# A change to a kernel

A Trainium2 kernel in raw Bass. Each change is traced through the code before it is run; then its result is given, and at the end why.

## The inputs

From the reference program:

~~~python
kernel_name = 'mk_hybrid_d1_jaxref_r8_9cba43'
~~~

The reference program's inputs, by name, type and shape:

~~~text
L0_attn_a_x: float32 [32, 256, 128]
L0_attn_a_Wq: float32 [128, 128]
L0_attn_a_Wk: float32 [128, 128]
L0_attn_a_Wv: float32 [128, 128]
L0_attn_a_Walpha: float32 [128, 16]
L0_attn_a_Wbeta: float32 [128, 16]
L0_attn_a_A_log: float32 [16]
L0_attn_a_dt_bias: float32 [16]
L0_attn_a_Wgate: float32 [128, 128]
L0_attn_a_Wout: float32 [128, 128]
L0_attn_a_rms_w: float32 [8]
L0_attn_b_W_qkv: float32 [128, 384]
L0_attn_b_W_q_lsr: float32 [16, 8, 32]
L0_attn_b_W_k_lsr: float32 [16, 8, 32]
L0_attn_b_lsr_core: float32 [16, 32]
L0_attn_b_W_o: float32 [128, 128]
L0_ffn_Wg: float32 [128, 8]
L0_ffn_W1: float32 [8, 128, 512]
L0_ffn_b1: float32 [8, 512]
L0_ffn_W2: float32 [8, 512, 128]
L0_ffn_b2: float32 [8, 128]
~~~

## The kernel

This version passes the check below. Parts that the changes do not touch are left out, as marked.

~~~python
import math
from contextlib import ExitStack
import concourse.bass as bass
from concourse import mybir
F32 = mybir.dt.float32
F16 = mybir.dt.float16
BF16 = mybir.dt.bfloat16
ALU = mybir.AluOpType
ACT = mybir.ActivationFunctionType
AX_X = mybir.AxisListType.X
P = 128
E = 128
H = 16
D = E // H
B = 32
T = 256
# ... lines 17 to 75 left out
def scan(nc, ctx, A, ident, head_ones, bank):
    with ExitStack() as tmp:
        def sb(name, shape, dt=F32):
            return tmp.enter_context(nc.sbuf_tensor(name, shape, dt))
        def sem(name):
            return ctx.enter_context(nc.semaphore(name))
# ... lines 82 to 84 left out
        one = sb("one", [P, 1])
# ... lines 86 to 466 left out
        def _(dve):
# ... lines 468 to 473 left out
            def prep(name, i, p):
# ... lines 475 to 482 left out
                def hl(x):
# ... lines 484 to 577 left out
            def chunk(i, p):
# ... lines 579 to 589 left out
                for t in range(TC):
# ... lines 591 to 599 left out
                    v.tensor_tensor(prod[p][:, t, :, 0:D].rearrange("p (h i) j -> p h i j", h=HL), hij(prev),
                                    kabS[p][:, 32 * t:32 * t + 32].rearrange("p (h j) -> p h j", h=HL).unsqueeze(2)
                                    .to_broadcast([P, HL, D, D]), ALU.mult).then_inc(chain, 1)
# ... lines 603 to 607 left out
                    v.tensor_tensor(hij(outer[:, :]),
                                    delta[:, :].rearrange("p (h i) -> p h i", h=HL).unsqueeze(3)
                                    .to_broadcast([P, HL, D, D]), kt, ALU.mult).then_inc(chain, 1)
# ... lines 611 to 620 left out
NX = 8
F = 512
FC = F // P
NT = B * T // P
BS = 256
BR = BS // P
NB = 2 * NT // BR + NX
NS = NB * BS
NA = NS // P
TQ = 8
AHEAD = 4
ROUND = 1.5 * 2.0 ** 23
CB = B * T // BS
SPLIT = 8.0
BODY = 4
HSPLIT = 4.0
class Experts:
    def __init__(self, sb, sem):
# ... lines 639 to 645 stand in the diff
        self.gates = [sb(f"gates{k}", [P, NT]) for k in range(2)]
        self.wgate = sb("w_router", [P, NX])
        self.b1 = sb("b1_cols", [P, NX, FC])
        self.b2 = sb("b2_rows", [P, NX, P])
        self.b2_parts = sb("b2_parts", [3, NX, P], F16)
        self.ones3 = sb("ones3", [3, P], F16)
        self.before = sb("before", [P, P], F16)
        self.all16 = sb("all16", [P, P], F16)
        self.expert_m8 = sb("expert_m8", [P, NX])
        self.block_row = sb("block_row", [P, NB])
# ... lines 656 to 658 left out
        self.slot_tile = sb("slot_tile", [P, NA], F16)
        self.nth = sb("nth", [P, 2 * NT])
        self.row = sb("row", [P, 1])
def setup_experts(nc, ctx, tmp, block, A, X, ident, bank):
    def sb(name, shape, dt=F32):
        return tmp.enter_context(nc.sbuf_tensor(name, shape, dt))
    def sem(name):
        return ctx.enter_context(nc.semaphore(name))
# ... lines 667 to 673 left out
    split, b2_kept, small_in, b2_in, high, low, masked, iotas, copied, turned = (
        sem(n) for n in ("b2_split", "b2_kept", "small_in", "b2_in", "high", "low", "masked", "iotas", "copied", "turned"))
    @block.sync
    def _(sp):
        sp.dma_start(X.wgate[:, :], A["Wg"]).then_inc(small_in, 16)
        sp.dma_start(biases[:, :], A["b1"].rearrange("e (c p) -> (e c) p", c=FC)).then_inc(small_in, 16)
# ... lines 680 to 683 left out
        for k in range(3):
            sp.wait_ge(split, 1 + 2 * k + 1)
            sp.dma_start(X.b2_parts[k:k + 1, :, :].rearrange("o e d -> o (e d)"), b2_part[k][:, :]).then_inc(b2_kept, 16)
        sp.wait_ge(b2_kept, 16 * 3)
    @block.tensor
    def _(pe):
        pe.wait_ge(small_in, 16 * 2)
        n = NX * FC
        nc.tensor.transpose(bank[5][:, 0:n], biases[:, :], ident[0:n, 0:n]).then_inc(turned, 1)
    @block.gpsimd
    def _(pool):
# ... lines 695 to 710 left out
    def _(act):
# ... lines 712 to 714 left out
        for k, w in enumerate((X.w1, X.w2)):
            act.wait_ge(raw_in[k], 16)
            nc.scalar.activation(w[0][:, :, :, :].rearrange("p e c d -> p (e c d)"),
                                 raw[k][:, :, :].rearrange("p e f -> p (e f)"), ACT.Copy,
                                 scale=2.0 ** SPLIT).then_inc(high, 1)
    @block.vector
    def _(dve):
# ... lines 722 to 751 left out
def ffn(nc, ctx, A, X, ident, bank, name, src):
    with ExitStack() as tmp:
        def sb(n, shape, dt=F32):
            return tmp.enter_context(nc.sbuf_tensor(f"{name}_{n}", shape, dt))
        def sem(n):
            return own.get(f"{name}_{n}")
# ... lines 758 to 770 left out
        ce = sb("ce", [P, NX + 1])
        cnt, nb, bend, bstart, adj = (sb(n, [P, NX]) for n in ("cnt", "nb", "bend", "bstart", "adj"))
        over = sb("over", [P, NX, CB])
        past = sb("past", [P, NB, NX])
        blk = sb("blk", [P, NB])
        pos, tile, col = (sb(n, [P, 2, NT]) for n in ("pos", "tile", "col"))
        isb = [sb(f"isb{p}", [P, TQ, P], F16) for p in range(2)]
        isa = [sb(f"isa{p}", [P, TQ, 2, NA], F16) for p in range(2)]
        found = sb("found", [P, 2, NA])
        one, inverse, trow, held, tid, second, token = (sb(n, [P, NA]) for n in (
            "one", "inverse", "trow", "held", "tid", "second", "token"))
        tokeni = sb("tokeni", [P, NA], mybir.dt.int32)
        blki = sb("blki", [P, NB], mybir.dt.int32)
        xs = [sb(f"xs{p}", [P, BR, P]) for p in range(AHEAD)]
        xh, xl = ([sb(f"{n}{p}", [P, BS], F16) for p in range(2)] for n in ("xh", "xl"))
        h32 = [sb(f"h32_{p}", [P, FC, BS]) for p in range(2)]
        hh, hl = ([sb(f"{n}{p}", [P, FC, BS], F16) for p in range(2)] for n in ("hh", "hl"))
        ys = [sb(f"ys{p}", [P, BR, P]) for p in range(AHEAD)]
# ... lines 789 to 799 left out
        fetched = X.fetched
# ... lines 801 to 805 left out
        R = {n: k + 1 for k, n in enumerate(ROUTE)}
# ... lines 807 to 829 left out
        def expert(eng, regs, half, p):
            return eng.snap(regs[AHEAD * half + p], min_val=0, max_val=NX - 1)
        def back_by(i, p, n):
            return (i, p - n) if p >= n else (i - 1, p - n + AHEAD)
        def on_by(i, p, n):
            return (i, p + n) if p + n < AHEAD else (i + 1, p + n - AHEAD)
        def within(i, p, n):
            return not isinstance(i, int) or AHEAD * i + p + n < NB
        def last_group(i, p):
            return isinstance(i, int) and i == NG // 2 - 1 and p == 1
        def early(x):
            return isinstance(x, int) and x < 2
# ... lines 842 to 861 left out
            def fetch(j):
                for r in range(BR):
                    pool.indirect_dma_start(xs[j % AHEAD][:, r, :], None, A["normed"], bass.IndirectOffsetOnAxis(
                        ap=tokeni[:, BR * j + r:BR * j + r + 1], axis=0)).then_inc(fetched[j % AHEAD], 16)
# ... lines 866 to 893 left out
            def step(i, p):
                if not last_group(i, p):
                    turn_tokens(*((i, 1) if p == 0 else (i + 1, 0)))
                logits_of(i, p)
# ... lines 898 to 916 left out
            def turn(i, p):
                j, b = AHEAD * i + p, p % 2
                pe.wait_ge(fetched[p], 32 * (i + 1))
                if not early(j):
                    pe.wait_ge(x_low, j - 1)
                for r in range(BR):
                    ins = nc.tensor.transpose(ps_x[b][:, P * r:P * r + P], xs[p][:, r, :], ident[:, :])
                ins.then_inc(xT_ps, 1)
# ... lines 925 to 951 left out
            def step(i, p, half):
                up(i, p, expert(pe, regs, half, p))
                if p == AHEAD - 2 and within(i, 0, AHEAD):
                    load_experts(pe, regs, 1 - half, i + 1)
                if within(i, p, 2):
                    turn(*on_by(i, p, 2))
                if not (isinstance(i, int) and AHEAD * i + p < 1):
                    ii, pp = back_by(i, p, 1)
                    down(ii, pp, expert(pe, regs, half if p >= 1 else 1 - half, pp))
# ... lines 961 to 963 left out
        def _(act):
# ... lines 965 to 981 left out
            def step(i, p):
                if not last_group(i, p):
                    norm(*((i, 1) if p == 0 else (i + 1, 0)))
                copy(i, p)
# ... lines 986 to 988 left out
            def rows(i, p):
                act.wait_ge(onehots, 2 * i + p + 1)
                nc.scalar.activation(isa[p][:, :, 1, :], isa[p][:, :, 0, :], ACT.Copy, scale=X.row[:, :]).then_inc(rowed, 1)
# ... lines 992 to 994 left out
            def high(i, p):
                j, b = AHEAD * i + p, p % 2
                act.wait_ge(xT_ps, j + 1)
                if not early(j):
                    act.wait_ge(h_ps, FC * (j - 1))
                nc.scalar.activation(xh[b][:, :], bank[b][:, 0:BS], ACT.Copy).then_inc(x_high, 1)
            def relu(i, p, e):
                j, b = AHEAD * i + p, p % 2
                if not early(j):
                    act.wait_ge(h_low, 2 * (j - 1))
                for c in range(FC):
                    act.wait_ge(h_ps, FC * j + c // 2 * 2 + 2)
                    nc.scalar.activation(h32[b][:, c, :], bank[2 + 2 * b + c // 2][:, BS * (c % 2):BS * (c % 2) + BS],
                                         ACT.Relu, bias=X.b1[:, bass.ds(e, 1), c],
                                         scale=2.0 ** (HSPLIT - SPLIT)).then_inc(h_relu, 1)
            def high_half(i, p):
                j, b = AHEAD * i + p, p % 2
                act.wait_ge(h_relu, FC * j + FC)
                if not early(j):
                    act.wait_ge(y_ps, j - 1)
                nc.scalar.activation(hh[b][:, 2:4, :], h32[b][:, 2:4, :], ACT.Copy).then_inc(h_high1, 1)
# ... lines 1016 to 1018 left out
            def step(i, p, half):
                relu(i, p, expert(act, regs, half, p))
                high_half(i, p)
                if within(i, p, 2):
                    high(*on_by(i, p, 2))
                if p == AHEAD - 1 and within(i, 0, AHEAD):
                    load_experts(act, regs, 1 - half, i + 1)
            quads(act, step)
        @block.vector
        def _(dve):
# ... lines 1029 to 1057 left out
            def step(i, p):
                if not last_group(i, p):
                    measure(*((i, 1) if p == 0 else (i + 1, 0)))
                normalise(i, p)
                if not early(2 * i + p):
                    keep(i - 1, p)
# ... lines 1064 to 1067 left out
            def did(n, ins):
                ins.then_inc(route, 1)
                dve.wait_ge(route, R[n])
# ... lines 1071 to 1098 left out
            did("cnt", v.tensor_tensor(cnt[:, :], ce[:, 1:NX + 1], ce[:, 0:NX], ALU.subtract))
            did("over", v.tensor_tensor(over[:, :, :], cnt[:, :].unsqueeze(2).to_broadcast([P, NX, CB]),
                                        X.slot_row[:, :].unsqueeze(1).to_broadcast([P, NX, CB]), ALU.is_gt))
            did("nb", v.tensor_reduce(nb[:, :], over[:, :, :], AX_X, ALU.add))
            did("bend", v.tensor_tensor_scan(bend[:, :], X.onesrow[:, 0:NX], nb[:, :], 0.0, ALU.mult, ALU.add))
            did("bstart", v.tensor_tensor(bstart[:, :], bend[:, :], nb[:, :], ALU.subtract))
            did("adj", v.scalar_tensor_tensor(adj[:, :], bstart[:, :], float(BS), ce[:, 0:NX], ALU.mult, ALU.subtract))
# ... lines 1106 to 1127 left out
            did("blk", v.tensor_reduce(blk[:, :], past[:, :, :], AX_X, ALU.add))
            did("blki", v.tensor_scalar(blki[:, :], blk[:, :], NX - 1.0, None, ALU.min))
# ... lines 1130 to 1132 left out
            did("w2", v.tensor_tensor(g2[:, :], ex[:, :], g1[:, :], ALU.mult))
            dve.wait_ge(counted, 2 * NT // TQ)
            did("sums_kept", v.tensor_copy(found[:, :, :].rearrange("p a n -> p (a n)"), bank[5][:, 0:2 * NA]))
            n = found[:, 0, :]
            did("one", v.tensor_scalar(one[:, :], n, 1.0, None, ALU.max))
# ... lines 1138 to 1141 left out
            did("held", v.tensor_scalar(held[:, :], n, 0.5, None, ALU.is_gt))
# ... lines 1143 to 1147 left out
            did("token", v.tensor_copy(tokeni[:, :], token[:, :]))
            did("posi", v.tensor_copy(X.posi[:, :, :], pos[:, :, :]))
            regs = expert_registers(dve)
            def x_lo(i, p):
                j, b = AHEAD * i + p, p % 2
                dve.wait_ge(x_high, j + 1)
                v.tensor_tensor(xl[b][:, :], bank[b][:, 0:BS], xh[b][:, :], ALU.subtract).then_inc(x_low, 1)
            def h_split(i, p, c):
                j, b = AHEAD * i + p, p % 2
                if c == 0:
                    dve.wait_ge(h_relu, FC * j + 2)
                    if not early(j):
                        dve.wait_ge(y_ps, j - 1)
                    v.tensor_copy(hh[b][:, 0:2, :], h32[b][:, 0:2, :]).then_inc(h_high0, 1)
                    dve.wait_ge(h_high0, j + 1)
                else:
                    dve.wait_ge(h_high1, j + 1)
                v.tensor_tensor(hl[b][:, 2 * c:2 * c + 2, :], h32[b][:, 2 * c:2 * c + 2, :], hh[b][:, 2 * c:2 * c + 2, :],
                                ALU.subtract).then_inc(h_low, 1)
            def rows(i, p, e):
                j, b = AHEAD * i + p, p % 2
                dve.wait_ge(y_ps, j + 1)
                if not (isinstance(j, int) and j < AHEAD):
                    dve.wait_ge(kept[p], 16 * i)
                v.scalar_tensor_tensor(ys[p][:, :, :], bank[6 + b][:, 0:BS].rearrange("p (r d) -> p r d", d=P),
                                       2.0 ** (-HSPLIT - SPLIT), X.b2[:, bass.ds(e, 1), :].to_broadcast([P, BR, P]),
                                       ALU.mult, ALU.add).then_inc(ys_s, 1)
# ... lines 1175 to 1177 left out
            def step(i, p, half):
# ... lines 1179 to 1184 left out
                h_split(i, p, 1)
                if not (isinstance(j, int) and j < 1):
                    ii, pp = back_by(i, p, 1)
                    rows(ii, pp, expert(dve, regs, half if p >= 1 else 1 - half, pp))
            quads(dve, step)
# ... lines 1190 to 1200 stand in the diff
              "tile0", "tile1", "tile", "col", "past", "blk", "beyond", "place", "twin", "twin_pair", "more", "kept_pair", "pair_of",
              "past_first", "lo_of", "ramp_of", "start_of", "hi_done", "lo_done",
              "sums_kept", "one", "inverse", "row0", "row1", "row", "held", "id0", "id", "id_held", "empty", "firsts_kept", "moved", "moved_sum", "firsts_all", "filled",
              "token0", "token"]
def ffn_pairs(nc, ctx, A, X, ident, bank, name, dst):
    with ExitStack() as tmp:
        def sb(n, shape, dt=F32):
            return tmp.enter_context(nc.sbuf_tensor(f"{name}_{n}", shape, dt))
        def sem(n):
            return own.get(f"{name}_{n}")
# ... lines 1211 to 1225 left out
        ones_all = sb("ones_all", [P, NP2 * NT])
        pair_row = sb("pair_row", [P, NP2])
        pair_iota = sb("pair_iota", [P, NP2 + NBP], mybir.dt.int32)
        block_row = sb("block_row", [P, NBP])
        first_of = sb("first_of", [P, NX - 2])
        ce = sb("ce", [P, NP2 + 1])
        cnt, nb, bend, bstart, adj = (sb(n, [P, NP2]) for n in ("cnt", "nb", "bend", "bstart", "adj"))
        past = sb("past", [P, NBP, NP2])
        past_first = sb("past_first", [P, NBP, NX - 2])
        place, more = (sb(n, [P, SPARE]) for n in ("place", "more"))
        twin, moved = (sb(n, [P, SPARE, SPARE]) for n in ("twin", "moved"))
        first_row = sb("first_row", [P, NBP])
        blk, beyond, lo_of, ramp_of, start_of = (
            sb(n, [P, NBP]) for n in ("blk", "beyond", "lo_of", "ramp_of", "start_of"))
# ... lines 1240 to 1261 stand in the diff
        x_part = [sem(f"x_part{k}") for k in range(8)]
        x_in = sem("x_in")
        xn_kept = [sem(f"xn_kept{p}") for p in range(2)]
        fetched, scattered = X.row_fetched, X.row_scattered
        xt = A["rows"][:, 0:E]
        normt = A["rows"][:, E:2 * E].rearrange("(g q p) e -> g p q e", q=Q, p=P)
        gatet = A["rows"][:, 2 * E:2 * E + 2].rearrange("(t p) k -> p t k", p=P)
        outt = dst.rearrange("b t e -> (b t) e")
        NG = NT // Q
        block = tmp.enter_context(nc.Block())
        R = {n: k + 1 for k, n in enumerate(PAIR_ROUTE)}
        def pairs(eng, count, step):
            for p in range(2):
                step(0, p)
            with eng.Fori(1, count // 2 - 1) as i:
                for p in range(2):
# ... lines 1278 to 1310 stand in the diff
            return isinstance(x, int) and x < 2
        @block.sync
        def _(sp):
# ... lines 1314 to 1318 left out
                sp.wait_ge(x_part[k], 16)
                sp.sem_inc(x_in, NG // parts)
# ... lines 1321 to 1327 stand in the diff
            pool.memset(eps[:, :], LN_EPS).then_inc(eps_set, 1)
            pool.memset(ce[:, 0:1], 0.0).then_inc(eps_set, 1)
            pool.memset(ones_all[:, :], 1.0).then_inc(eps_set, 1)
            pool.iota(pair_iota[:, 0:NP2], pattern=[[1, NP2]], base=0, channel_multiplier=0).then_inc(eps_set, 1)
            pool.iota(pair_iota[:, NP2:], pattern=[[1, NBP]], base=0, channel_multiplier=0).then_inc(eps_set, 1)
# ... lines 1333 to 1354 stand in the diff
                g = 2 * i + p
                pe.wait_ge(xnr, g + 1)
                if not early(g):
# ... lines 1358 to 1371 left out
            def step(i, p):
                if not last_group(i, p):
                    turn_tokens(*((i, 1) if p == 0 else (i + 1, 0)))
                logits_of(i, p)
# ... lines 1376 to 1380 left out
            for k in range(NP2 // SB):
                mk = mask[:, SB * k:SB * k + SB, :].rearrange("p e t -> p (e t)")
                nc.tensor.matmul(bank[4 + k][:, 0:SB * NT], X.before[:, :], mk, start=True, stop=True).then_inc(sums, 1)
            def find(i, p):
# ... lines 1385 to 1450 stand in the diff
            act.wait_ge(eps_set, 5 + len(FIRST_OF))
            def norm(i, p):
                g = 2 * i + p
                act.wait_ge(aggr, g + 1)
                nc.scalar.activation(lnv[p][:, :], mv[p][:, :, 1], ACT.Ln, bias=eps[:, :]).then_inc(rstd_s, 1)
                act.wait_ge(rstd_s, 2 * g + 1)
                nc.scalar.activation(rstd[p][:, :], lnv[p][:, :], ACT.Exp, scale=-0.5).then_inc(rstd_s, 1)
            def copy(i, p):
# ... lines 1459 to 1462 left out
                nc.scalar.activation(xT[p][:, :], bank[6 * p][:, :], ACT.Copy).then_inc(xTr, 1)
# ... lines 1464 to 1466 left out
            def step(i, p):
                if not last_group(i, p):
                    norm(*((i, 1) if p == 0 else (i + 1, 0)))
                copy(i, p)
# ... lines 1471 to 1473 left out
            def rows(i, p):
                act.wait_ge(onehots, 2 * i + p + 1)
                nc.scalar.activation(isa[p][:, :, 1, :], isa[p][:, :, 0, :], ACT.Copy, scale=X.row[:, :]).then_inc(rowed, 1)
            pairs(act, NT // TQ, rows)
# ... lines 1478 to 1505 stand in the diff
            quads(act, step)
        @block.vector
        def _(dve):
# ... lines 1509 to 1532 left out
            def keep(i, p):
                g = 2 * i + p
                dve.wait_ge(logits, g + 1)
                v.tensor_copy(L[:, bass.ds(g * Q, Q), :].rearrange("p q e -> p (q e)"), bank[1 + p][:, 0:NX * Q]).then_inc(L_cp, 1)
            v.tensor_copy(pair_row[:, :], pair_iota[:, 0:NP2]).then_inc(stats_seen, 1)
            v.tensor_copy(block_row[:, :], pair_iota[:, NP2:]).then_inc(stats_seen, 1)
            measure(0, 0)
            def step(i, p):
                if not last_group(i, p):
                    measure(*((i, 1) if p == 0 else (i + 1, 0)))
                normalise(i, p)
                if not early(2 * i + p):
                    keep(i - 1, p)
# ... lines 1546 to 1550 left out
            def did(n, ins):
                ins.then_inc(route, 1)
                dve.wait_ge(route, R[n])
# ... lines 1554 to 1577 left out
            did("w2", v.tensor_tensor(g2[:, :], ex[:, :], g1[:, :], ALU.mult))
# ... lines 1579 to 1584 left out
            dve.wait_ge(sums, NP2 // SB)
            for k in range(NP2 // SB):
                ins = v.tensor_copy(tot[:, SB * k:SB * k + SB, :].rearrange(flat), bank[k][:, 0:SB * NT])
            did("tot", ins)
            did("cum", v.tensor_tensor_scan(cum[:, :, :].rearrange(flat), ones_all[:, :], tot[:, :, :].rearrange(flat),
                                            0.0, ALU.mult, ALU.add))
# ... lines 1591 to 1602 stand in the diff
                                      tot[:, SB * k:SB * k + SB, :].rearrange(flat), ALU.add)
            did("base", ins)
            did("slot", v.tensor_tensor(base[:, :, :], base[:, :, :], adj[:, :].unsqueeze(2).to_broadcast([P, NP2, NT]), ALU.add))
# ... lines 1606 to 1611 left out
            def onehot(i, p):
                u = 2 * i + p
                if not early(u):
                    dve.wait_ge(counted, u - 1)
# ... lines 1616 to 1622 stand in the diff
            did("past", v.tensor_tensor(past[:, :, :], block_row[:, :].unsqueeze(2).to_broadcast([P, NBP, NP2]),
# ... lines 1624 to 1637 stand in the diff
            did("ramp_of", v.tensor_scalar(ramp_of[:, :], lo_of[:, :], -0.5, NX - 1.5, ALU.mult, ALU.add))
            did("start_of", v.tensor_tensor(start_of[:, :], lo_of[:, :], ramp_of[:, :], ALU.mult))
# ... lines 1640 to 1646 stand in the diff
            did("row0", v.tensor_tensor(trow[:, :], found[:, 1, :], inverse[:, :], ALU.mult))
            did("row1", v.tensor_scalar(trow[:, :], trow[:, :], ROUND, None, ALU.add))
            did("row", v.tensor_scalar(trow[:, :], trow[:, :], -ROUND, None, ALU.add))
            did("held", v.tensor_scalar(held[:, :], n, 0.5, None, ALU.is_gt))
            did("id0", v.tensor_scalar(tid[:, :], n, float(P), -float(P), ALU.mult, ALU.add))
            did("id", v.tensor_tensor(tid[:, :], tid[:, :], trow[:, :], ALU.add))
            did("id_held", v.tensor_tensor(tid[:, :], tid[:, :], held[:, :], ALU.mult))
            did("empty", v.tensor_scalar(empty[:, :], n, 0.5, None, ALU.is_lt))
            dve.wait_ge(firsts, 1)
            did("firsts_kept", v.tensor_copy(first_row[:, :], bank[1][:, 0:NBP]))
# ... lines 1657 to 1700 stand in the diff
ROW = 32
AS = 4.0
# ... lines 1703 to 1706 left out
        self.wq = [sb(f"wq_{n}", [P, HG, P], F16) for n in "hl"]
        self.wk = [sb(f"wk_{n}", [P, HG, P], F16) for n in "hl"]
        self.wv = [sb(f"wv_{n}", [P, P], F16) for n in "hl"]
# ... lines 1710 to 1717 left out
def setup_attention(nc, ctx, tmp, block, A, X, ident, head_ones, bank):
    def sb(name, shape, dt=F32):
        return tmp.enter_context(nc.sbuf_tensor(name, shape, dt))
    def sem(name):
        return ctx.enter_context(nc.semaphore(name))
# ... lines 1723 to 1725 left out
    core = sb("core", [P, DL])
# ... lines 1727 to 1732 left out
    rows = sb("rows", [P, P])
# ... lines 1734 to 1737 left out
    def _(sp):
# ... lines 1739 to 1745 left out
    def _(pool):
# ... lines 1747 to 1757 left out
    def _(pe):
# ... lines 1759 to 1767 left out
    def _(dve):
# ... lines 1769 to 1771 left out
        def did(ins):
            ins.then_inc(steps, 1)
            n[0] += 1
            dve.wait_ge(steps, n[0])
# ... lines 1776 to 1826 left out
def attention(nc, ctx, A, X, experts, ident, bank, src, mid, dst):
    with ExitStack() as tmp:
        def sb(n, shape, dt=F32):
            return tmp.enter_context(nc.sbuf_tensor(f"att_{n}", shape, dt))
        def sem(n):
            return own.get(f"att_{n}")
# ... lines 1833 to 1842 left out
        xh, xl = ([sb(f"{n}{p}", [P, T], F16) for p in range(2)] for n in ("xh", "xl"))
# ... lines 1844 to 1869 left out
        ps_s, ps_st, ps_y, ps_x = bank[0:2], bank[2:4], bank[4:6], bank[6:8]
# ... lines 1871 to 2376 left out
        def sb(name, shape, dt=F32):
            return ctx.enter_context(nc.sbuf_tensor(name, shape, dt))
        def sem(name):
            return ctx.enter_context(nc.semaphore(name))
        bank = [ctx.enter_context(nc.psum_tensor(f"bank{k}", [P, 512], F32)) for k in range(8)]
        ident = sb("ident", [P, P])
# ... lines 2383 to 2400 left out
def kernel(**inputs):
# ... lines 2402 to 2405 left out
    arrays, A = {}, {}
    for name, long_name in INPUTS.items():
        a = np.ascontiguousarray(inputs[long_name])
        arrays[f"in_{name}"] = a
        A[name] = nc.dram_tensor(f"in_{name}", a.shape, mybir.dt.from_np(a.dtype), kind="ExternalInput").ap()
    for name in ("x1", "x2"):
        A[name] = nc.dram_tensor(name, (B, T, E), F32).ap()
    A["normed"] = nc.dram_tensor("normed", (B * T, E), F32).ap()
    A["rows"] = nc.dram_tensor("token_rows", (B * T, RW), F32).ap()
    A["slots"] = nc.dram_tensor("slots", (NS, E), F32).ap()
    A["out"] = nc.dram_tensor("out", (B, T, E), F32, kind="ExternalOutput").ap()
# ... lines 2417 to 2419 left out
~~~

## The check

Each version is built for the chip and then run in the instruction-level simulator with its race detector on. The run must end, and the outputs must be finite and agree with the reference within bounds. A version can fail by a data race, a semaphore race, a deadlock, NaN or inf, wrong values, a read of memory that it has not written, or a refusal by the build. The simulator fills memory that was never written with NaN and refuses most reads of bytes that still belong to an earlier tile.

## Change 1, to the kernel above

~~~diff
--- before.py
+++ after.py
@@ -639,7 +639,7 @@
         self.w1 = [sb(f"w1_{n}", [P, NX, FC, P], F16) for n in "hl"]
         self.w2 = [sb(f"w2_{n}", [P, NX, FC, P], F16) for n in "hl"]
         self.fetched = [sem(f"fetched{g}") for g in range(AHEAD)]
-        self.row_fetched = [sem(f"row_fetched{g}") for g in range(2 * AHEAD)]
+        self.row_fetched = [sem(f"row_fetched{g}") for g in range(AHEAD)]
         self.row_scattered = [sem(f"row_scattered{g}") for g in range(AHEAD)]
         self.gathered = [sem(f"gathered{g}") for g in range(2)]
         self.posi = sb("posi", [P, 2, NT], mybir.dt.int32)
@@ -1190,11 +1190,14 @@
             rows(NB // AHEAD - 1, AHEAD - 1, expert(dve, regs, (NB // AHEAD - 1) % 2, AHEAD - 1))
     own.release()
 NP2 = NX * (NX - 1) // 2
-NBP = 96
+NBP = 60
+NHS = 2 * NBP
+NAP = BR * NBP
 RW = 2 * E + 2
 FIRST_OF = [a * (2 * NX - 1 - a) // 2 for a in range(1, NX - 1)]
 SB = 7
-SPARE = NBP - NT
+FULL = B * T // BS
+SPARE = NBP - FULL
 PAIR_ROUTE = ["m1", "eq1", "cand1", "i1", "O1", "L2", "m2", "eq2", "cand2", "i2", "d", "lo", "hi", "ramp", "start", "pair",
               "mask", "den", "w1", "w2", "swap", "gap", "turned", "g_lo", "g_hi",
               "tot", "cum", "excl", "cend", "cnt", "nb0", "nb1", "nb", "bend", "bstart", "adj", "base", "slot", "p", "pos",
@@ -1240,22 +1243,22 @@
         blki = sb("blki", [P, NBP, 2], mybir.dt.int32)
         pos, tile, col = (sb(n, [P, NT]) for n in ("pos", "tile", "col"))
         isb = [sb(f"isb{p}", [P, TQ, P], F16) for p in range(2)]
-        isa = [sb(f"isa{p}", [P, TQ, 2, NBP], F16) for p in range(2)]
-        found = sb("found", [P, 2, NBP])
-        one, inverse, trow, held, tid, empty, filled, token = (sb(n, [P, NBP]) for n in (
+        isa = [sb(f"isa{p}", [P, TQ, 2, NAP], F16) for p in range(2)]
+        found = sb("found", [P, 2, NAP])
+        one, inverse, trow, held, tid, empty, filled, token = (sb(n, [P, NAP]) for n in (
             "one", "inverse", "trow", "held", "tid", "empty", "filled", "token"))
-        tokeni = sb("tokeni", [P, NBP], mybir.dt.int32)
-        xs = [sb(f"xs{p}", [P, RW]) for p in range(2 * AHEAD)]
-        xh, xl = ([sb(f"{n}{p}", [P, P], F16) for p in range(2)] for n in ("xh", "xl"))
-        h32 = [[sb(f"h32_{p}{k}", [P, FC, P]) for k in range(2)] for p in range(2)]
-        hh, hl = ([[sb(f"{n}{p}{k}", [P, FC, P], F16) for k in range(2)] for p in range(2)] for n in ("hh", "hl"))
-        half_out = [sb(f"half_out{p}", [P, P]) for p in range(2)]
-        ys = [sb(f"ys{p}", [P, P]) for p in range(AHEAD)]
+        tokeni = sb("tokeni", [P, NAP], mybir.dt.int32)
+        xs = [sb(f"xs{p}", [P, BR, RW]) for p in range(AHEAD)]
+        xh, xl = ([sb(f"{n}{p}", [P, BS], F16) for p in range(2)] for n in ("xh", "xl"))
+        h32 = [sb(f"h32_{k}", [P, FC, BS]) for k in range(2)]
+        hh, hl = ([sb(f"{n}{k}", [P, FC, BS], F16) for k in range(2)] for n in ("hh", "hl"))
+        half_out = sb("half_out", [P, BR, P])
+        ys = [sb(f"ys{p}", [P, BR, P]) for p in range(AHEAD)]
         (eps_set, aggr, rstd_s, xnr, xTp, xTr, logits, L_cp, route, ex_s, sums, firsts, gates_kept,
-         xT_ps, x_high, x_low, h_ps, h_relu, h_high, h_low, y_ps, y_half, ys_s) = (
+         xT_ps, x_high, x_low, h_ps, h_relu, h_high0, h_high1, h_low, y_ps, y_read) = (
             sem(n) for n in ("eps_set", "aggregated", "rstd", "normed", "xT_in_psum", "xT_ready", "logits", "logits_kept",
                              "route", "exps", "sums", "firsts", "gates_kept", "block_xT", "x_high", "x_low", "h_in_psum",
-                             "h_relu", "h_high", "h_low", "y_in_psum", "y_half", "ys_ready"))
+                             "h_relu", "h_high0", "h_high1", "h_low", "y_in_psum", "y_read"))
         onehots, rowed, counted = (sem(n) for n in ("onehots", "rowed", "counted"))
         stats = sem("stats")
         stats_seen = sem("stats_seen")
@@ -1278,33 +1281,31 @@
                     step(i, p)
             for p in range(2):
                 step(count // 2 - 1, p)
-        NQD = NBP // AHEAD
-        LOOPS = (NQD - 4) // BODY
         def quads(eng, step):
-            for i in range(2):
-                for p in range(AHEAD):
-                    step(i, p, i % 2, i // 2)
-            with eng.Fori(0, LOOPS) as body:
+            for p in range(AHEAD):
+                step(0, p, 0, 0)
+            with eng.Fori(0, (NHS // AHEAD - 2) // BODY) as body:
                 for u in range(BODY):
                     for p in range(AHEAD):
-                        step(body * BODY + (2 + u), p, u % 2, body * (BODY // 2) + (1 + u // 2))
-            for i in range(NQD - 2, NQD):
-                for p in range(AHEAD):
-                    step(i, p, i % 2, i // 2)
+                        step(body * BODY + (1 + u), p, (1 + u) % 2, body * (BODY // 2) + (1 + u) // 2)
+            for p in range(AHEAD):
+                step(NHS // AHEAD - 1, p, 1, NHS // AHEAD // 2 - 1)
         def expert_registers(eng):
-            return [eng.alloc_register(f"{name}_expert{k}") for k in range(4 * AHEAD)]
+            return [eng.alloc_register(f"{name}_expert{k}") for k in range(2 * AHEAD)]
         def load_experts(eng, regs, half, i):
-            j = AHEAD * i
-            at = blki[0:1, j:j + AHEAD, :] if isinstance(j, int) else blki[0:1, bass.ds(j, AHEAD), :]
-            eng.reg_load(regs[2 * AHEAD * half:2 * AHEAD * half + 2 * AHEAD], at.rearrange("o j k -> o (j k)"))
-        def expert(eng, regs, half, p, k):
-            return eng.snap(regs[2 * AHEAD * half + 2 * p + k], min_val=0, max_val=NX - 1)
+            j = AHEAD // 2 * i
+            at = blki[0:1, j:j + AHEAD // 2, :] if isinstance(j, int) else blki[0:1, bass.ds(j, AHEAD // 2), :]
+            eng.reg_load(regs[AHEAD * half:AHEAD * half + AHEAD], at.rearrange("o j k -> o (j k)"))
+        def expert(eng, regs, half, p):
+            return eng.snap(regs[AHEAD * half + p], min_val=0, max_val=NX - 1)
         def back_by(i, p, half, oct, n):
             return (i, p - n, half, oct) if p >= n else (i - 1, p - n + AHEAD, 1 - half, oct - 1 if half == 0 else oct)
         def on_by(i, p, half, oct, n):
             return (i, p + n, half, oct) if p + n < AHEAD else (i + 1, p + n - AHEAD, 1 - half, oct + 1 if half == 1 else oct)
         def within(i, p, n):
-            return not isinstance(i, int) or AHEAD * i + p + n < NBP
+            return not isinstance(i, int) or AHEAD * i + p + n < NHS
+        def block_of(i, p):
+            return AHEAD // 2 * i + p // 2
         def last_group(i, p):
             return isinstance(i, int) and i == NG // 2 - 1 and p == 1
         def early(x):
@@ -1321,7 +1322,7 @@
             sp.wait_ge(route, R["g_hi"])
             sp.dma_start(gatet, gates[:, :, :]).then_inc(gates_kept, 16)
             for k in range(AHEAD):
-                sp.wait_ge(scattered[k], 16 * (NBP // AHEAD))
+                sp.wait_ge(scattered[k], 16 * BR * (NBP // AHEAD))
             sp.wait_ge(gates_kept, 16)
         @block.gpsimd
         def _(pool):
@@ -1333,22 +1334,24 @@
             for k, n in enumerate(FIRST_OF):
                 pool.memset(first_of[:, k:k + 1], float(n)).then_inc(eps_set, 1)
             def fetch(j):
-                pool.indirect_dma_start(xs[j % (2 * AHEAD)][:, :], None, A["rows"], bass.IndirectOffsetOnAxis(
-                    ap=tokeni[:, j:j + 1], axis=0)).then_inc(fetched[j % (2 * AHEAD)], 16)
+                for r in range(BR):
+                    pool.indirect_dma_start(xs[j % AHEAD][:, r, :], None, A["rows"], bass.IndirectOffsetOnAxis(
+                        ap=tokeni[:, BR * j + r:BR * j + r + 1], axis=0)).then_inc(fetched[j % AHEAD], 16)
             def put(j):
-                pool.wait_ge(ys_s, j + 1)
-                pool.indirect_dma_start(outt, bass.IndirectOffsetOnAxis(ap=tokeni[:, j:j + 1], axis=0),
-                                        ys[j % AHEAD][:, :], None).then_inc(scattered[j % AHEAD], 16)
+                for r in range(BR):
+                    pool.indirect_dma_start(outt, bass.IndirectOffsetOnAxis(ap=tokeni[:, BR * j + r:BR * j + r + 1], axis=0),
+                                            ys[j % AHEAD][:, r, :], None).then_inc(scattered[j % AHEAD], 16)
             for p in range(2):
                 pool.wait_ge(xn_kept[p], 16 * (NG // 2))
             pool.wait_ge(gates_kept, 16)
             pool.wait_ge(route, R["token"])
-            for j in range(2 * AHEAD - 2):
+            for j in range(AHEAD):
                 fetch(j)
-            for j in range(2, NBP + 2):
-                put(j - 2)
-                if j + 2 * AHEAD - 4 < NBP:
-                    fetch(j + 2 * AHEAD - 4)
+            for j in range(NBP):
+                pool.wait_ge(y_read, 2 * j + 2)
+                if j + AHEAD < NBP:
+                    fetch(j + AHEAD)
+                put(j)
         @block.tensor
         def _(pe):
             def turn_tokens(i, p):
@@ -1385,66 +1388,67 @@
                 u = 2 * i + p
                 pe.wait_ge(rowed, u + 1)
                 for q in range(TQ):
-                    ins = nc.tensor.matmul(bank[0][:, 0:2 * NBP], isb[p][:, q, :], isa[p][:, q, :, :].rearrange("p a n -> p (a n)"),
+                    ins = nc.tensor.matmul(bank[0][:, 0:2 * NAP], isb[p][:, q, :], isa[p][:, q, :, :].rearrange("p a n -> p (a n)"),
                                            start=(isinstance(u, int) and u == 0 and q == 0),
                                            stop=(isinstance(u, int) and u == NT // TQ - 1 and q == TQ - 1))
                 ins.then_inc(counted, 1)
             pairs(pe, NT // TQ, find)
             pe.wait_ge(route, R["id_held"])
-            nc.tensor.matmul(bank[1][:, 0:NBP], ones_all[0:1, 0:P], tid[0:1, :], start=True, stop=True).then_inc(firsts, 1)
+            nc.tensor.matmul(bank[1][:, 0:NBP], ones_all[0:1, 0:P], tid[0:1, 0:NAP:BR], start=True, stop=True).then_inc(firsts, 1)
             pe.wait_ge(route, R["filled"])
             ps_x = bank[0:2]
             ps_h = [bank[2:4], bank[4:6]]
             ps_y = bank[6:8]
             regs = expert_registers(pe)
             def turn(i, p, half, oct):
-                j, b = AHEAD * i + p, p % 2
-                pe.wait_ge(fetched[AHEAD * half + p], 16 * (oct + 1))
+                j, b = block_of(i, p), p // 2
+                pe.wait_ge(fetched[2 * half + b], 16 * BR * (oct + 1))
                 if not early(j):
                     pe.wait_ge(x_low, j - 1)
-                nc.tensor.transpose(ps_x[b][:, 0:P], xs[AHEAD * half + p][:, E:2 * E], ident[:, :]).then_inc(xT_ps, 1)
-            def up(i, p, k, e):
-                j, b = AHEAD * i + p, p % 2
+                for r in range(BR):
+                    ins = nc.tensor.transpose(ps_x[b][:, P * r:P * r + P], xs[2 * half + b][:, r, E:2 * E], ident[:, :])
+                ins.then_inc(xT_ps, 1)
+            def up(i, p, e):
+                s, j, b, k = AHEAD * i + p, block_of(i, p), p // 2, p % 2
                 if k == 0:
                     pe.wait_ge(x_low, j + 1)
-                if not early(j):
-                    pe.wait_ge(h_relu, 2 * (j - 2) + k + 1)
+                if not early(s):
+                    pe.wait_ge(h_relu, FC * (s - 1))
                 for c in range(FC):
+                    o = ps_h[k][c // 2][:, BS * (c % 2):BS * (c % 2) + BS]
                     for n, (w, x) in enumerate(((0, xh), (0, xl), (1, xh))):
-                        ins = nc.tensor.matmul(ps_h[b][k][:, P * c:P * c + P],
-                                               X.w1[w][:, bass.ds(e, 1), c, :].rearrange("p o d -> p (o d)"), x[b][:, :],
+                        ins = nc.tensor.matmul(o, X.w1[w][:, bass.ds(e, 1), c, :].rearrange("p o d -> p (o d)"), x[b][:, :],
                                                start=(n == 0), stop=(n == 2))
-                ins.then_inc(h_ps, 1)
-            def down(i, p, k, e):
-                j, b = AHEAD * i + p, p % 2
-                if k == 0 and not early(j):
-                    pe.wait_ge(ys_s, j - 1)
-                pe.wait_ge(h_low, 2 * j + k + 1)
-                o = ps_y[b][:, P * k:P * k + P]
-                nc.tensor.matmul(o, X.ones3[0:3, :], X.b2_parts[0:3, bass.ds(e, 1), :].rearrange("p o d -> p (o d)"),
-                                 start=True, stop=False)
-                for c in range(FC):
-                    for n, (w, h) in enumerate(((0, hh), (0, hl), (1, hh))):
-                        ins = nc.tensor.matmul(o, h[b][k][:, c, :], X.w2[w][:, bass.ds(e, 1), c, :].rearrange("p o d -> p (o d)"),
-                                               start=False, stop=(c == FC - 1 and n == 2))
+                    ins.then_inc(h_ps, 1)
+            def down(i, p, e):
+                s, k = AHEAD * i + p, p % 2
+                if not early(s):
+                    pe.wait_ge(y_read, s - 1)
+                for r in range(BR):
+                    o = ps_y[k][:, P * r:P * r + P]
+                    nc.tensor.matmul(o, X.ones3[0:3, :], X.b2_parts[0:3, bass.ds(e, 1), :].rearrange("p o d -> p (o d)"),
+                                     start=True, stop=False)
+                    for c in range(FC):
+                        if r == 0 and c % 2 == 0:
+                            pe.wait_ge(h_low, 2 * s + c // 2 + 1)
+                        for n, (w, h) in enumerate(((0, hh), (0, hl), (1, hh))):
+                            ins = nc.tensor.matmul(o, h[k][:, c, P * r:P * r + P],
+                                                   X.w2[w][:, bass.ds(e, 1), c, :].rearrange("p o d -> p (o d)"),
+                                                   start=False, stop=(c == FC - 1 and n == 2))
                 ins.then_inc(y_ps, 1)
             load_experts(pe, regs, 0, 0)
             turn(0, 0, 0, 0)
-            turn(0, 1, 0, 0)
             def step(i, p, half, oct):
-                for k in range(2):
-                    up(i, p, k, expert(pe, regs, half, p, k))
+                up(i, p, expert(pe, regs, half, p))
                 if p == AHEAD - 2 and within(i, 0, AHEAD):
                     load_experts(pe, regs, 1 - half, i + 1)
-                if within(i, p, 2):
+                if p % 2 == 0 and within(i, p, 2):
                     turn(*on_by(i, p, half, oct, 2))
                 if not (isinstance(i, int) and AHEAD * i + p < 1):
-                    ii, pp, before_half, _ = back_by(i, p, half, oct, 1)
-                    for k in range(2):
-                        down(ii, pp, k, expert(pe, regs, before_half, pp, k))
+                    ii, pp, other, _ = back_by(i, p, half, oct, 1)
+                    down(ii, pp, expert(pe, regs, other, pp))
             quads(pe, step)
-            for k in range(2):
-                down(NQD - 1, AHEAD - 1, k, expert(pe, regs, (NQD - 1) % 2, AHEAD - 1, k))
+            down(NHS // AHEAD - 1, AHEAD - 1, expert(pe, regs, 1, AHEAD - 1))
         @block.scalar
         def _(act):
             nc.scalar.preload_act_table_set("natural_log_exp_and_others")
@@ -1478,28 +1482,32 @@
             act.wait_ge(route, R["filled"])
             regs = expert_registers(act)
             def high(i, p):
-                j, b = AHEAD * i + p, p % 2
+                j, b = block_of(i, p), p // 2
                 act.wait_ge(xT_ps, j + 1)
                 if not early(j):
-                    act.wait_ge(h_ps, 2 * (j - 1))
-                nc.scalar.activation(xh[b][:, :], bank[b][:, 0:P], ACT.Copy).then_inc(x_high, 1)
-            def relu(i, p, k, e):
-                j, b = AHEAD * i + p, p % 2
-                if not early(j):
-                    act.wait_ge(h_low, 2 * (j - 2) + k + 1)
-                act.wait_ge(h_ps, 2 * j + k + 1)
+                    act.wait_ge(h_ps, 2 * FC * (j - 1))
+                nc.scalar.activation(xh[b][:, :], bank[b][:, 0:BS], ACT.Copy).then_inc(x_high, 1)
+            def relu(i, p, e):
+                s, k = AHEAD * i + p, p % 2
+                if not early(s):
+                    act.wait_ge(h_low, 2 * (s - 1))
                 for c in range(FC):
-                    ins = nc.scalar.activation(h32[b][k][:, c, :], bank[2 + 2 * b + k][:, P * c:P * c + P],
-                                               ACT.Relu, bias=X.b1[:, bass.ds(e, 1), c],
-                                               scale=2.0 ** (HSPLIT - SPLIT))
-                ins.then_inc(h_relu, 1)
+                    act.wait_ge(h_ps, FC * s + c // 2 * 2 + 2)
+                    nc.scalar.activation(h32[k][:, c, :], bank[2 + 2 * k + c // 2][:, BS * (c % 2):BS * (c % 2) + BS],
+                                         ACT.Relu, bias=X.b1[:, bass.ds(e, 1), c],
+                                         scale=2.0 ** (HSPLIT - SPLIT)).then_inc(h_relu, 1)
+            def high_half(i, p):
+                s, k = AHEAD * i + p, p % 2
+                act.wait_ge(h_relu, FC * s + FC)
+                if not early(s):
+                    act.wait_ge(y_ps, s - 1)
+                nc.scalar.activation(hh[k][:, 2:4, :], h32[k][:, 2:4, :], ACT.Copy).then_inc(h_high1, 1)
             load_experts(act, regs, 0, 0)
             high(0, 0)
-            high(0, 1)
             def step(i, p, half, oct):
-                relu(i, p, 0, expert(act, regs, half, p, 0))
-                relu(i, p, 1, expert(act, regs, half, p, 1))
-                if within(i, p, 2):
+                relu(i, p, expert(act, regs, half, p))
+                high_half(i, p)
+                if p % 2 == 0 and within(i, p, 2):
                     high(*on_by(i, p, half, oct, 2)[0:2])
                 if p == AHEAD - 1 and within(i, 0, AHEAD):
                     load_experts(act, regs, 1 - half, i + 1)
@@ -1591,12 +1599,12 @@
             did("excl", v.tensor_tensor(tot[:, :, :], cum[:, :, :], tot[:, :, :], ALU.subtract))
             did("cend", v.tensor_copy(ce[:, 1:NP2 + 1], cum[:, :, NT - 1]))
             did("cnt", v.tensor_tensor(cnt[:, :], ce[:, 1:NP2 + 1], ce[:, 0:NP2], ALU.subtract))
-            did("nb0", v.tensor_scalar(nb[:, :], cnt[:, :], 1.0 / P, (P - 1) / (2.0 * P), ALU.mult, ALU.add))
+            did("nb0", v.tensor_scalar(nb[:, :], cnt[:, :], 1.0 / BS, (BS - 1) / (2.0 * BS), ALU.mult, ALU.add))
             did("nb1", v.tensor_scalar(nb[:, :], nb[:, :], ROUND, None, ALU.add))
             did("nb", v.tensor_scalar(nb[:, :], nb[:, :], -ROUND, None, ALU.add))
             did("bend", v.tensor_tensor_scan(bend[:, :], ones_all[:, 0:NP2], nb[:, :], 0.0, ALU.mult, ALU.add))
             did("bstart", v.tensor_tensor(bstart[:, :], bend[:, :], nb[:, :], ALU.subtract))
-            did("adj", v.scalar_tensor_tensor(adj[:, :], bstart[:, :], float(P), ce[:, 0:NP2], ALU.mult, ALU.subtract))
+            did("adj", v.scalar_tensor_tensor(adj[:, :], bstart[:, :], float(BS), ce[:, 0:NP2], ALU.mult, ALU.subtract))
             dve.wait_ge(sums, 2 * (NP2 // SB))
             for k in range(NP2 // SB):
                 ins = v.tensor_tensor(base[:, SB * k:SB * k + SB, :].rearrange(flat), bank[4 + k][:, 0:SB * NT],
@@ -1616,7 +1624,7 @@
                 for q in range(TQ):
                     at = bass.ds(u * TQ + q, 1)
                     v.tensor_scalar(isb[p][:, q, :], X.slot_col[:, :], col[:, at], None, ALU.is_equal)
-                    ins = v.tensor_scalar(isa[p][:, q, 0, :], X.slot_tile[:, 0:NBP], tile[:, at], X.nth[:, at],
+                    ins = v.tensor_scalar(isa[p][:, q, 0, :], X.slot_tile[:, 0:NAP], tile[:, at], X.nth[:, at],
                                           ALU.is_equal, ALU.mult)
                 ins.then_inc(onehots, 1)
             pairs(dve, NT // TQ, onehot)
@@ -1624,14 +1632,14 @@
                                         bend[:, :].unsqueeze(1).to_broadcast([P, NBP, NP2]), ALU.is_ge))
             did("blk", v.tensor_reduce(blk[:, :], past[:, :, :], AX_X, ALU.add))
             did("beyond", v.tensor_scalar(beyond[:, :], blk[:, :], NP2 - 0.5, None, ALU.is_gt))
-            did("place", v.tensor_scalar(place[:, :], block_row[:, NT:], bend[:, NP2 - 1:], None, ALU.subtract))
+            did("place", v.tensor_scalar(place[:, :], block_row[:, FULL:], bend[:, NP2 - 1:], None, ALU.subtract))
             did("twin", v.tensor_tensor(twin[:, :, :], place[:, :].unsqueeze(2).to_broadcast([P, SPARE, SPARE]),
                                         block_row[:, 0:SPARE].unsqueeze(1).to_broadcast([P, SPARE, SPARE]), ALU.is_equal))
             did("twin_pair", v.tensor_tensor(moved[:, :, :], twin[:, :, :],
                                              blk[:, 0:SPARE].unsqueeze(1).to_broadcast([P, SPARE, SPARE]), ALU.mult))
             did("more", v.tensor_reduce(more[:, :], moved[:, :, :], AX_X, ALU.add))
             did("kept_pair", v.scalar_tensor_tensor(blk[:, :], beyond[:, :], -float(NP2), blk[:, :], ALU.mult, ALU.add))
-            did("pair_of", v.tensor_tensor(blk[:, NT:], blk[:, NT:], more[:, :], ALU.add))
+            did("pair_of", v.tensor_tensor(blk[:, FULL:], blk[:, FULL:], more[:, :], ALU.add))
             did("past_first", v.tensor_tensor(past_first[:, :, :], blk[:, :].unsqueeze(2).to_broadcast([P, NBP, NX - 2]),
                                          first_of[:, :].unsqueeze(1).to_broadcast([P, NBP, NX - 2]), ALU.is_ge))
             did("lo_of", v.tensor_reduce(lo_of[:, :], past_first[:, :, :], AX_X, ALU.add))
@@ -1640,7 +1648,7 @@
             did("hi_done", v.scalar_tensor_tensor(blki[:, :, 1], blk[:, :], 1.0, start_of[:, :], ALU.add, ALU.subtract))
             did("lo_done", v.tensor_copy(blki[:, :, 0], lo_of[:, :]))
             dve.wait_ge(counted, NT // TQ)
-            did("sums_kept", v.tensor_copy(found[:, :, :].rearrange("p a n -> p (a n)"), bank[0][:, 0:2 * NBP]))
+            did("sums_kept", v.tensor_copy(found[:, :, :].rearrange("p a n -> p (a n)"), bank[0][:, 0:2 * NAP]))
             n = found[:, 0, :]
             did("one", v.tensor_scalar(one[:, :], n, 1.0, None, ALU.max))
             did("inverse", v.reciprocal(inverse[:, :], one[:, :]))
@@ -1657,44 +1665,51 @@
             did("moved", v.tensor_tensor(moved[:, :, :], twin[:, :, :],
                                          first_row[:, 0:SPARE].unsqueeze(1).to_broadcast([P, SPARE, SPARE]), ALU.mult))
             did("moved_sum", v.tensor_reduce(more[:, :], moved[:, :, :], AX_X, ALU.add))
-            did("firsts_all", v.tensor_tensor(first_row[:, NT:], first_row[:, NT:], more[:, :], ALU.add))
-            did("filled", v.tensor_tensor(filled[:, :], empty[:, :], first_row[:, :], ALU.mult))
+            did("firsts_all", v.tensor_tensor(first_row[:, FULL:], first_row[:, FULL:], more[:, :], ALU.add))
+            did("filled", v.tensor_tensor(filled[:, :].rearrange("p (j r) -> p j r", r=BR), empty[:, :].rearrange("p (j r) -> p j r", r=BR),
+                                          first_row[:, :].unsqueeze(2).to_broadcast([P, NBP, BR]), ALU.mult))
             did("token0", v.tensor_tensor(token[:, :], tid[:, :], filled[:, :], ALU.add))
             did("token", v.tensor_copy(tokeni[:, :], token[:, :]))
             def x_lo(i, p):
-                j, b = AHEAD * i + p, p % 2
+                j, b = block_of(i, p), p // 2
                 dve.wait_ge(x_high, j + 1)
-                v.tensor_tensor(xl[b][:, :], bank[b][:, 0:P], xh[b][:, :], ALU.subtract).then_inc(x_low, 1)
-            def h_split(i, p, k):
-                j, b = AHEAD * i + p, p % 2
-                dve.wait_ge(h_relu, 2 * j + k + 1)
-                if not early(j):
-                    dve.wait_ge(y_ps, 2 * (j - 2) + k + 1)
-                v.tensor_copy(hh[b][k][:, :, :], h32[b][k][:, :, :]).then_inc(h_high, 1)
-                dve.wait_ge(h_high, 2 * j + k + 1)
-                v.tensor_tensor(hl[b][k][:, :, :], h32[b][k][:, :, :], hh[b][k][:, :, :], ALU.subtract).then_inc(h_low, 1)
-            def rows(i, p, half):
-                j, b = AHEAD * i + p, p % 2
-                x = xs[AHEAD * half + p]
-                dve.wait_ge(y_ps, 2 * j + 2)
-                v.scalar_tensor_tensor(half_out[b][:, :], bank[6 + b][:, 0:P], x[:, 2 * E:2 * E + 1], x[:, 0:E],
-                                       ALU.mult, ALU.add).then_inc(y_half, 1)
-                dve.wait_ge(y_half, j + 1)
-                if not (isinstance(j, int) and j < AHEAD):
-                    dve.wait_ge(scattered[p], 16 * i)
-                v.scalar_tensor_tensor(ys[p][:, :], bank[6 + b][:, P:2 * P], x[:, 2 * E + 1:2 * E + 2], half_out[b][:, :],
-                                       ALU.mult, ALU.add).then_inc(ys_s, 1)
+                v.tensor_tensor(xl[b][:, :], bank[b][:, 0:BS], xh[b][:, :], ALU.subtract).then_inc(x_low, 1)
+            def h_split(i, p, c):
+                s, k = AHEAD * i + p, p % 2
+                if c == 0:
+                    dve.wait_ge(h_relu, FC * s + 2)
+                    if not early(s):
+                        dve.wait_ge(y_ps, s - 1)
+                    v.tensor_copy(hh[k][:, 0:2, :], h32[k][:, 0:2, :]).then_inc(h_high0, 1)
+                    dve.wait_ge(h_high0, s + 1)
+                else:
+                    dve.wait_ge(h_high1, s + 1)
+                v.tensor_tensor(hl[k][:, 2 * c:2 * c + 2, :], h32[k][:, 2 * c:2 * c + 2, :], hh[k][:, 2 * c:2 * c + 2, :],
+                                ALU.subtract).then_inc(h_low, 1)
+            def rows(i, p, half, oct):
+                s, k = AHEAD * i + p, p % 2
+                n = 2 * half + p // 2
+                dve.wait_ge(y_ps, s + 1)
+                if k == 1:
+                    dve.wait_ge(y_read, s)
+                    if not (isinstance(s, int) and s < 2 * AHEAD):
+                        dve.wait_ge(scattered[n], 16 * BR * oct)
+                for r in range(BR):
+                    x = xs[n][:, r, :]
+                    ins = v.scalar_tensor_tensor(ys[n][:, r, :] if k else half_out[:, r, :], bank[6 + k][:, P * r:P * r + P],
+                                                 x[:, 2 * E + k:2 * E + k + 1], half_out[:, r, :] if k else x[:, 0:E],
+                                                 ALU.mult, ALU.add)
+                ins.then_inc(y_read, 1)
             x_lo(0, 0)
-            x_lo(0, 1)
             def step(i, p, half, oct):
+                if p % 2 == 1 and within(i, p, 1):
+                    x_lo(*on_by(i, p, half, oct, 1)[0:2])
                 h_split(i, p, 0)
-                if within(i, p, 2):
-                    x_lo(*on_by(i, p, half, oct, 2)[0:2])
                 h_split(i, p, 1)
                 if not (isinstance(i, int) and AHEAD * i + p < 1):
-                    rows(*back_by(i, p, half, oct, 1)[0:3])
+                    rows(*back_by(i, p, half, oct, 1))
             quads(dve, step)
-            rows(NQD - 1, AHEAD - 1, (NQD - 1) % 2)
+            rows(NHS // AHEAD - 1, AHEAD - 1, 1, NHS // AHEAD // 2 - 1)
     own.release()
 DL = 32
 TB = T // P
~~~

### Trace

1. Hunks in order.
 - `row_fetched` goes from 8 semaphores to 4.
 - `NBP` goes from 96 to 60. New names are `NHS`=120, `NAP`=120 and `FULL`=32, and `SPARE` becomes 28.
 - The `isa`, `found`, `token` family takes width `NAP`. `xs`, `ys`, `h32`, `hh`, `hl` and `half_out` are reshaped for 256-row blocks. New semaphores are `h_high0`, `h_high1` and `y_read`.
 - `quads`, `load_experts`, `expert` and `block_of` now walk half steps s (block, expert k).
 - The sync tail count is doubled by BR.
 - Pool `fetch` and `put` issue two DMAs per block.
 - PE `find`, `firsts`, `turn`, `up` and `down` change, as do ACT `high`, `relu` and `high_half`.
 - DVE routing uses BS, `NAP` and `FULL`. `x_lo`, `h_split` and `rows` change.

2. Sizes. NT=64, BS=256, NP2=28. The worst number of blocks is floor((8192+28*255)/256)=59, which fits 60. The fewest is 32=FULL. `nb0` computes cnt/256+255/512: cnt 0 gives 0.498 and rounds to 0, cnt 1 gives 0.502 and rounds to 1, cnt 256 gives 1.498 and rounds to 1. That is a ceiling.

3. Twins. `place` = j-total for j in 32..59. With total 32 the largest is 27, with total 59 block 59 has place 0. Both lie in 0..SPARE-1=27. Blocks 0..27 are always real since total is at least 32. `block_row[:, FULL:]`, `blk[:, FULL:]` and `first_row[:, FULL:]` are all 28 wide, equal to `more`.

4. Slots. `adj` uses BS, so a block occupies tiles 2j and 2j+1, at most index 119. `X.slot_tile` has NA=72*256/128=144 columns, so `0:NAP` fits. `find` writes 240 fp32 columns of bank 0, under 512. `tid[0:1, 0:NAP:BR]` gives 60 columns, the first row of tile 2j, which is filled in each real block. `filled` broadcasts it over r, so an empty second tile gets a token of the same pair. `tid` is zero where empty, so `token0` is right.

5. Space in bytes per partition. Growth: isa 1536, found 192, eight NAP tensors 768, tokeni 96, xh/xl 1024, ys 2048, total 5664. Shrinkage: past 4032, twin and moved 1920, past_first 864, total 6816. xs stays 8256, h32 8192, hh/hl 8192, half_out 1024. The sum falls.

6. `quads`. Trips of Fori: (30-2)//4=7, covering i=1..28. u=0, body=0: i=1, half 1, oct 0. u=1: i=2, half 0, oct 1. body=1, u=0: i=5, half 1, oct 2. Last i=29, half 1, oct 14. All match half=i%2, oct=i//2. `back_by` from i=2, p=0 gives i=1, half 1, oct 0. Correct.

7. Registers. Each quad loads four values for blocks 2i and 2i+1. Flat index 2*(p//2)+p%2 = p. PE reloads the other half at p=2, after `down` at p=0 took it. ACT reloads at p=3 and has no delayed use.

8. Fetch. Block j uses `fetched[j%4]`, and 2*half+b equals j%4. The wait is 32*(oct+1): block 0 waits 32, block 5 waits 64 on slot 1, block 59 waits 480. Pool reissues the slot in `fetch(j + AHEAD)` only after `y_read` reaches 2j+2, which is `rows` of both halves of block j. Could the two DMAs of one semaphore satisfy a wait early? The Trainium skill on DMA warns of partial counts. Here the full 32 of a generation is demanded and the next generation starts only after consumption, so this closes.

9. x path. `turn(j)` writes bank j%2 after `x_low` reaches j-1, i.e. x_lo(j-2) done. `high(j)` waits h_ps 8(j-1): the ups of blocks to j-2 have read xh. `x_lo(j)` waits x_high j+1. `up` with k=0 waits x_low j+1.

10. h path. `up(s)` waits h_relu 4(s-1), so relu(s-2) has emptied banks 2+2k and 3+2k. `relu` waits 4s+2 before the first bank and 4s+4 before the second, so ACT reads one bank while PE fills the other. `h32[k]` reuse waits h_low 2(s-1). `hh[k]` and `hl[k]` reuse wait y_ps s-1, on both ACT and DVE. `down` waits h_low 2s+1 before c=0 and 2s+2 before c=2, all covered when r=1 starts.

11. PSUM groups. In `down`, r=1 starts with `start=True` in the bank of r=0. The Trainium skill's PSUM page says this clears bits over the bank, not data. The r=0 group is finished by then, so nothing is lost. The same holds for the c pairs in `up`. `down(s)` waits y_read s-1, so rows(s-2) has left bank 6+k.

12. `rows`. s=0 writes `half_out`. s=1 waits `y_read` 1 and reads it. Is the single `half_out` overwritten by s=2 too soon? Between them DVE runs `h_split(3, 0)`, whose `dve.wait_ge(h_high0, s + 1)` waits for a copy queued behind rows(1), and the Vector queue is strict FIFO. Closed. `ys[n]` is rewritten after scattered[n] reaches 32*oct. Block 4: 32. Block 59: 448, and the sync tail asks 480=15*32. At s=3 in the first loop trip oct is 0, a trivial wait.

13. Progress. DVE step 1 begins with x_lo(block 1). It needs high(1) from ACT step 0, which needs turn(1) from PE step 0 after up(0). None of these needs DVE step 1. At step s, PE `down(s-1)` needs h_low of DVE step s-1 and y_read of rows(s-3). Fetch j+1 needs only rows(2j-5). No cycle. At the end, s=117 makes x_lo(59) and s=119 makes none. PE's last turn is at s=116.

14. Scatter. `put` issues r=0 and r=1 with no wait between. In a block with an empty slot in tile 1, both DMAs write the block's first token row. Nothing orders them. Before the change the duplicates of a block sat in one DMA, and twins at least 32 blocks apart were ordered through `scattered`. The bytes written are equal: same token, same pair, same arithmetic. So values are safe. Adjacent puts were already unordered over the whole output, so a whole-tensor view of scatters would have refused the old code. Only a detector that resolves each index would object, and the printed lines do not show that.

15. Weighing. Counts, slots, banks, registers and routing all close. The riskiest new access is the duplicated first-token row across the two scatters of one block, harmless in value because `first_row` belongs to the same pair. A pass is forecast, with a data race as the alternative.

Verdict before the run: it passes the check (chance of passing: 75 in 100).

### Result

The version failed with a data race.

~~~text
RaceCondition: Single-core race (core 0)
WRITE(out) without proper synchronization with prior op WRITE(out) that updates row_scattered1 to 16, but this WRITE only waited on row_scattered1 >= 0. Both are SDMA packets (numbered per (queue, engine) ring, over the whole run, in the order their producers registered them): prior is packets on SWDGE queue 0 (qPoolDynamic) engines 0,5,6,7,8,9,10,11,12,13,14,15 (#286 on engine 0); current is packets on SWDGE queue 0 (qPoolDynamic) engines 0,1,2,3,4,5,6,7,8,9,10,11,12,13,14,15 (#287 on engine 0): the two DMAs spray these bytes over their engines differently (or the simulator does not know whic [cut]
Prior Instruction I-22343 :  PL DMACopy out=[dt.float32@out_set:[[128, 8192], [1, 128]]] in=[dt.float32@ffn2_ys1_set:[[256, 128], [1, 128]], dt.int32@ffn2_tokeni_set+2:[[120, 128], [1, 1]], R[Pool_last_index_22341]] queue=qPoolDynamic mode=Copy oob_is_err=True cce_op=AluOpType.bypass single_packet=False ant_dge_precooked=False  update:S[row_scattered1]+=16
Current Instruction I-22346 :  PL DMACopy out=[dt.float32@out_set:[[128, 8192], [1, 128]]] in=[dt.float32@ffn2_ys1_set+128:[[256, 128], [1, 128]], dt.int32@ffn2_tokeni_set+3:[[120, 128], [1, 1]], R[Pool_last_index_22344]] queue=qPoolDynamic mode=Copy oob_is_err=True cce_op=AluOpType.bypass single_packet=False ant_dge_precooked=False  update:S[row_scattered1]+=16
~~~

## Trying a fix

Step 14 names this fault: the current DMA reads `tokeni` column 3, the prior column 2, both from `ys[1]` of block 1. The current one waited only for `row_scattered1` >= 0, although the prior raises it to 16. The repair must order r=1 behind r=0's full count.

~~~diff
--- before.py
+++ after.py
@@ -1340,4 +1340,6 @@
             def put(j):
                 for r in range(BR):
+                    if r > 0:
+                        pool.wait_ge(scattered[j % AHEAD], 16 * (BR * (j // AHEAD) + r))
                     pool.indirect_dma_start(outt, bass.IndirectOffsetOnAxis(ap=tokeni[:, BR * j + r:BR * j + r + 1], axis=0),
                                             ys[j % AHEAD][:, r, :], None).then_inc(scattered[j % AHEAD], 16)
~~~

Before block j's second scatter, `scattered[j % AHEAD]` must reach 32 * (j // 4) + 16: all earlier generations, which `rows` already waited for, plus r=0. The r=1 increment follows that wait, so it cannot stand in. Totals stay 480. Nothing r=0 needs comes after the wait, so no deadlock arises. Twins lie at least 32 blocks apart and are ordered through `ys` reuse. Faults in later blocks remain the risk. Chance of passing: 87 in 100.

The patched version passed the check.

The run confirms that r=1 behind the full count of r=0 clears the race and that the check finds no other fault behind it; no chip ran the patched version. The wait is real ordering and cures the reported race, with every 256-row block kept. It gives up the overlap of a block's two scatters, and Pool reaches the next `fetch` only after r=0 lands. `fetch` needs no such wait, since its repeated rows are only read.

## Why change 1 failed

Under the check, two DMAs that write the same bytes need a completion wait between them, whatever the bytes hold: by the Trainium skill's DMA page, neither one queue nor one engine orders their writes. The shared row is likely a padding row, since `filled` broadcasts `first_row` over `r`; no row is printed. Before the change one DMA wrote a block, so its duplicates never formed a pair of DMAs. By the code either order leaves the same row, so only the checker objects; no chip run shows this.

The trace in hindsight. Step 14 reached the pair, then let it go because "The bytes written are equal". Equal data makes the values safe, as it says, but it does not order the writes.

Its other ground pointed the other way. The earlier `put` waited only for `ys_s`, so neighbouring scatters over `outt` were unordered, yet that kernel passed. A detector treating each scatter as the whole tensor would have refused it. The detector therefore had to resolve the token indices, and resolved indices make a shared padding row a real overlap. "Only a detector that resolves each index would object" thus described the detector in use.

Step 14 also missed that a spare block sends both DMAs wholly to one row. By the count in step 2 at least one block is always spare.

To carry over. When one indirect scatter is split into several, check whether any index, padding included, repeats across the pieces. If one does, order the pieces by a wait for the earlier one's full count, or remove the repeat; the check asks this even when the repeated writes carry equal bytes.
